# A change to a kernel

A Trainium2 kernel in raw Bass. Each change is traced through the code before it is run; then its result is given, and at the end why.

## The inputs

From the reference program:

~~~python
kernel_name = 'mk_adaln_ffn_d2_seqx_r4_f4bc80'
~~~

The reference program's inputs, by name, type and shape:

~~~text
x: float32 [32, 256, 256]
cond_8: float32 [32, 8]
L0_cond_W_up: float32 [8, 512, 256]
L0_cond_b_up: float32 [8, 512]
L0_cond_W_gate: float32 [8, 512, 256]
L0_cond_b_gate: float32 [8, 512]
L0_cond_W_down: float32 [8, 256, 512]
L0_cond_b_down: float32 [8, 256]
L0_ffn_attn_norm_w: float32 [256]
L0_ffn_ffn_norm_w: float32 [256]
L0_ffn_wq: float32 [256, 256]
L0_ffn_wk: float32 [64, 256]
L0_ffn_wv: float32 [64, 256]
L0_ffn_wo: float32 [256, 256]
L0_ffn_gate_w: float32 [8, 256]
L0_ffn_expert_w: float32 [8, 256, 256]
L1_cond_W_base: float32 [256, 256]
L1_cond_b_base: float32 [256]
L1_cond_As: float32 [8, 16, 256]
L1_cond_Bs: float32 [8, 256, 16]
L1_ffn_gate_w: float32 [16, 256]
L1_ffn_Wg: float32 [16, 512, 256]
L1_ffn_Wu: float32 [16, 512, 256]
L1_ffn_Wd: float32 [16, 256, 512]
L1_ffn_Ws_g: float32 [512, 256]
L1_ffn_Ws_u: float32 [512, 256]
L1_ffn_Ws_d: float32 [256, 512]
~~~

## The kernel

This version passes the check below. Parts that the changes do not touch are left out, as marked.

~~~python
from contextlib import ExitStack
import concourse.bass as bass
from concourse import mybir
F32 = mybir.dt.float32
F32R = mybir.dt.float32r
BF16 = mybir.dt.bfloat16
SP, PE = mybir.EngineType.SP, mybir.EngineType.PE
U32 = mybir.dt.uint32
ALU = mybir.AluOpType
ACT = mybir.ActivationFunctionType
AX_X = mybir.AxisListType.X
P = 128
B, S, D = 32, 256, 256
TT = S // P
# ... lines 15 to 18 left out
def until(engine, semaphore, value):
    if not (isinstance(value, int) and value <= 0):
        engine.wait_ge(semaphore, value)
# ... lines 22 to 25 left out
def rolled(engine, first, body, last, written_out=1):
# ... lines 27 to 37 left out
    engine.nop(nofuse=True)
# ... lines 39 to 43 left out
NH, NKV, HD = 16, 4, 16
G = NH // NKV
VW = NKV * HD
HALF = 2 * HD
QB = G // 2
class AttentionConstants:
# ... lines 50 to 52 left out
    def __init__(self, nc, ctx, sem):
        def sb(name, shape, dt=F32):
            return ctx.enter_context(nc.sbuf_tensor(name, shape, dt))
# ... lines 56 to 62 stand in the diff
        self.wqk_raw = sb("wqk_raw", [P, KT, QB + 1, P])
        self.wqk_hi = sb("wqk_hi", [P, KT, QB + 1, P], F32R)
        self.wqk_lo = sb("wqk_lo", [P, KT, QB + 1, P], F32R)
        self.wv_raw = sb("wv_raw", [P, KT, VW])
        self.wv = sb("wv", [P, KT, 2 * VW], F32R)
        self.wo_raw = sb("wo_raw", [P, KT, D])
# ... lines 69 to 74 left out
        self.earlier = sb("earlier", [P, P], BF16)
# ... lines 76 to 80 left out
        self.own_row = sb("own_row", [P, EM])
# ... lines 82 to 88 stand in the diff
        def sb(name, shape, dt=F32):
            return ctx.enter_context(nc.sbuf_tensor(name, shape, dt))
# ... lines 91 to 146 left out
        def _(sp):
            sp.dma_start(cond_sb[:], cond).then_inc(cond_in, 16)
            def load_x(j, par):
# ... lines 150 to 153 left out
                sp.dma_start(x_raw[par][:], x_t[bass.ds(i, 1)].rearrange("b p k s -> (b p) k s")).then_inc(x_in[par], 16)
# ... lines 155 to 161 stand in the diff
                return sp.value_load(expert_row[0:1, bass.ds(i, 1)], min_val=0, max_val=E0 - 1)
# ... lines 163 to 198 left out
                front.load(sp, b)
# ... lines 200 to 207 stand in the diff
        def _(act):
# ... lines 209 to 242 left out
            def first_ug_high():
                act.wait_ge(ug_in[0], 16)
                for n in range(PARTS):
                    nc.scalar.activation(part_of_ug(ug_hi[0][:], n), part_of_ug(ug_raw[0][:, 0:UG], n), ACT.Copy).then_inc(ug_hi_done if n == PARTS - 1 else ug_part_hi, 1)
                nc.scalar.activation(ug_bias[0][:], ug_raw[0][:, UG:UG + 2 * HT0], ACT.Copy).then_inc(ug_hi_done, 1)
            def weights_high(n):
# ... lines 249 to 255 stand in the diff
                elif n in (2, 4):
                    t = n // 2 - 1
                    act.wait_ge(at.w_hi_done, 1)
# ... lines 259 to 270 left out
            def body(j, par, has_prev, has_next):
# ... lines 272 to 288 left out
                    front.square_sums(act, 1)
# ... lines 290 to 296 stand in the diff
            def store(j, par):
# ... lines 298 to 309 left out
        def _(dve):
# ... lines 311 to 389 left out
            def body(j, par, has_prev, has_next):
# ... lines 391 to 406 left out
                    front.mean_squares(dve, 1)
# ... lines 408 to 414 stand in the diff
        @block.tensor
# ... lines 416 to 476 left out
EM = 8
# ... lines 478 to 481 left out
EARLY = 96
# ... lines 483 to 487 left out
class Front:
    BATCHES = 2
    def __init__(self, nc, ctx, bank_ctx, sem, at, c0):
        def sb(name, shape, dt=F32):
            return ctx.enter_context(nc.sbuf_tensor(name, shape, dt))
        self.nc, self.at, self.c0 = nc, at, c0
        self.minus_half = sb("at_minus_half", [P, 2 * TT])
        self.c0n = [sb(f"c0n{p}", [P, TT, D]) for p in range(2)]
# ... lines 496 to 498 left out
        self.rstd = sb("rstd", [P, TT])
# ... lines 500 to 508 stand in the diff
        self.c0_out = [sem(f"c0_out{p}") for p in range(2)]
# ... lines 510 to 514 left out
        self.normed_done = sem("normed_done")
        self.norm_t_done = sem("at_norm_t_done")
# ... lines 517 to 532 stand in the diff
    def square_sums(self, act, b):
# ... lines 534 to 564 left out
    def keys_values(self, pe):
        at, nt_hi, nt_lo = self.at, self.nt_hi, self.nt_lo
# ... lines 567 to 569 left out
        for t in range(TT):
            toks = slice(t * P, (t + 1) * P)
            out = self.piece_b[:, S + t * 2 * VW:S + (t + 1) * 2 * VW]
# ... lines 573 to 600 stand in the diff
    nc.tensor.matmul(out[:, 0:width], lo[:, 0, toks], weights[:, 0, 0:width], start=False, stop=False)
def beside_last(nc, out, width, rows, toks, weights):
# ... lines 603 to 605 left out
def attention_phase(nc, sem, c0, at, front, x, sums, sorted_rows, results, routes, shared, we_source, later_weights, shared_sources, ended):
    with ExitStack() as ctx:
        def sb(name, shape, dt=F32):
            return ctx.enter_context(nc.sbuf_tensor(name, shape, dt))
        def bank(name):
# ... lines 611 to 628 stand in the diff
        ot_sb = [sb(f"ot_sb{q}", [P, G, P]) for q in range(2)]
        rinv = [sb(f"rinv{q}", [P, G, NKV]) for q in range(2)]
# ... lines 631 to 650 left out
        row = sb("row", [P, 2 * TT, 2])
        nothing = sb("nothing", [P, 2 * TT, 2])
# ... lines 653 to 659 left out
        jump = sb("jump", [P, EM])
# ... lines 661 to 668 left out
        tile_expert, tile_digit, tile_skip = (over[0:1].rearrange("p e n -> p (e n)")[:, n * TILES0:(n + 1) * TILES0] for n in range(3))
# ... lines 670 to 674 left out
# ... lines 675 to 681 stand in the diff
        done_sb = [normed[:], c0n[0][:], c0n[1][:], weights_diag0[:, 0, :].rearrange("p (c d) -> p c d", c=2)]
        turned = [ring[n].rearrange("p (c k s) -> p c k s", c=2, k=KT) for n in (2, 3, 4)]
        product = [ring[n].rearrange("p (c d) -> p c d", c=2) for n in (5, 0, 1)]
        set_done = sem("at_set_done")
# ... lines 686 to 695 left out
        max_t_done = sem("max_t_done")
# ... lines 697 to 699 left out
# ... lines 700 to 705 stand in the diff
# ... lines 706 to 718 left out
        list_a_step = sem("list_a_step")
# ... lines 720 to 732 left out
        FIRST, START, LAST = -3, -1, B - 1
        LIST_A, LIST_B, MOVES = 20, 27, 39
        WE_PARTS = 8
        PICKS, ROWS = 17, 4
        def later(i, n):
            return i[0], i[1] + n
        def exists(b):
            return not isinstance(b[0], int) or 0 <= 4 * b[0] + b[1] < B
        def times(a, b, c):
            return (4 * a) * b[0] + (a * b[1] + c)
# ... lines 743 to 755 left out
        def slot(round_, g):
            return ring[(4 * round_ + g) % SLOTS]
        def slot_pair(round_, h):
            return ring_pairs[(2 * round_ + h) % (SLOTS // 2)]
        def no_more_than(value, most):
            return min(value, most) if isinstance(value, int) else value
# ... lines 762 to 779 left out
        def _(sp):
            def load_to_add(b):
# ... lines 782 to 788 left out
# ... lines 789 to 798 stand in the diff
                sp.dma_start(sums[bass.ds(times(1, b, 0), 1)].rearrange("b p t d -> (b p) t d"), x_sb[b[1] % 4][:]).then_inc(sum_out[b[1] % 4], 16)
# ... lines 800 to 804 left out
            def load_later(n):
                if n < WE_PARTS:
                    sp.dma_start(part_of(routes.we, n), part_of(we_source, n)).then_inc(routes.we_in, 16)
                else:
                    dst, src, arrived = later_weights[n - WE_PARTS]
                    sp.dma_start(dst[:], src).then_inc(arrived, 16)
            def load_rows(s):
                if s == 0:
                    sp.wait_ge(turned_done[NKV - 1], 3 * (B - 1))
# ... lines 814 to 820 stand in the diff
# ... lines 821 to 830 left out
            def body(i):
# ... lines 832 to 842 left out
                if exists(later(i, 4)):
                    front.load(sp, i[1] + 4)
# ... lines 845 to 851 stand in the diff
# ... lines 852 to 877 left out
        def _(pool):
# ... lines 879 to 900 left out
            def body(i):
# ... lines 902 to 911 left out
                if exists(later(i, -5)):
                    scatter(later(i, -5), 1)
# ... lines 914 to 923 stand in the diff
# ... lines 924 to 964 left out
        def _(act):
# ... lines 966 to 983 left out
            def h_high(i):
                act.wait_ge(h_t_done, times(1, i, -1))
                nc.scalar.activation(ht_hi[:].rearrange("p k s -> p (k s)"), piece_b[:], ACT.Copy).then_inc(ht_hi_done, 1)
            def out_high(i):
                act.wait_ge(out_t_done, times(1, i, 0))
# ... lines 989 to 995 stand in the diff
# ... lines 996 to 1009 left out
                if has:
# ... lines 1011 to 1026 stand in the diff
                    out_high(i)
                if has:
                    empty_values(i, 0)
                for part in weight_parts(i):
                    act.wait_ge(routes.we_in, 16 * WE_PARTS)
                    nc.scalar.activation(part_of(routes.we_hi, part), part_of(routes.we, part), ACT.Copy,
                                         scale=at.norm2[:, part // 4:part // 4 + 1]).then_inc(we_hi_done, 1)
# ... lines 1034 to 1066 left out
        def _(dve):
            def maxima(b, r, h):
                dve.wait_ge(scores_done, times(12, b, 4 * r + 2 * h + 2))
                banks, groups = slot_pair(2 * r + 1, h)[:], slice(2 * h, 2 * h + 2)
                if r < 2:
                    out, src = neg_max[1][:, groups, 2 * r:2 * r + 2], banks.rearrange("p g (j s) -> p g j s", j=2)
# ... lines 1073 to 1081 stand in the diff
                dve.wait_ge(heads_done, times(2, i, q - 1))
                nc.vector.reciprocal(rinv[q][:].unsqueeze(3), by_head()[:, :, :, HD:HD + 1]).then_inc(rinv_done, 1)
# ... lines 1084 to 1178 left out
            def over_tiles(t, n, g=0):
                return t[0:1, g:].rearrange("p g s -> p (g s)")[:, 0:n * EM].rearrange("p (t e) -> p t e", e=EM)
            def count_a():
# ... lines 1182 to 1188 left out
                dve.wait_ge(list_a_step, 3)
                nc.vector.tensor_tensor(tiles_to[:], upto, tiles_of[:].unsqueeze(1).broadcast_to([P, EM, EM]), ALU.mult).then_inc(list_a_step, 1)
                nc.vector.tensor_scalar(jump[:], tiles_of[:], -1.0, float(REGION_TILES), ALU.mult, ALU.add).then_inc(list_a_step, 1)
# ... lines 1192 to 1208 stand in the diff
                dve.wait_ge(list_a_step, 10)
                nc.vector.tensor_tensor(tile_row[:, 0:EARLY], tile_skip[:, 0:EARLY], index[:, 0:EARLY], ALU.add).then_inc(list_a_step, 1)
                dve.wait_ge(list_a_step, 11)
# ... lines 1212 to 1224 left out
            LATE = TILES0 - EARLY
# ... lines 1226 to 1305 left out
            def body(i):
# ... lines 1307 to 1359 left out
                    divide(i, 1)
# ... lines 1361 to 1367 stand in the diff
                    keep_logits(i)
# ... lines 1369 to 1376 left out
                if picks:
# ... lines 1378 to 1383 stand in the diff
                    keep_shares(m_pick)
# ... lines 1385 to 1475 left out
        def _(pe):
# ... lines 1477 to 1479 left out
            def scores(i, r):
                b = later(i, 1)
# ... lines 1482 to 1502 stand in the diff
                        rows = slice(32 * g, 32 * g + 32)
                        out = slot(2 * r + 1, g).rearrange("p (c s) -> p c s", s=keys)[:, :, q * P + 32 * n:(q + 1) * P]
                        last = nc.tensor.matmul(out, at.placeb[rows, n, :], at.maskb[rows, 0:len(heads_), 0:left_], start=False, stop=(n == NKV - 1))
                        if n == NKV - 1:
                            last.then_inc(scores_done, 1)
# ... lines 1508 to 1525 stand in the diff
                until(pe, b_free, per_b(name, i))
            def values(i, q):
# ... lines 1528 to 1533 left out
                else:
                    pe.wait_ge(kept_done, times(8, b, 8))
# ... lines 1536 to 1550 stand in the diff
                    last = nc.tensor.transpose(piece_a[:, j * P:(j + 1) * P], ot_sb[q][:, j, :], at.ident[:])
# ... lines 1552 to 1573 left out
            def queries(i, c):
                if c == 0:
                    take_a("q", i)
                front.queries(pe, c)
# ... lines 1578 to 1608 left out
            def body(i):
# ... lines 1610 to 1632 left out
                    heads(i, 1)
# ... lines 1634 to 1647 stand in the diff
                if has_before:
# ... lines 1649 to 1716 left out
class Routes:
    def __init__(self, nc, ctx, we_in):
        def sb(name, shape, dt=F32):
            return ctx.enter_context(nc.sbuf_tensor(name, shape, dt))
        self.we_in = we_in
        self.share = sb("share_all", [P, B * TT * 2])
        self.row = sb("row_all", [P, B * TT * 2])
# ... lines 1724 to 1733 left out
        def sb(name, shape, dt=F32):
            return ctx.enter_context(nc.sbuf_tensor(name, shape, dt))
# ... lines 1736 to 1738 left out
        self.gu_lo = sb("sh_gu_lo", [P, 2 * KT * H1], F32R)
# ... lines 1740 to 1742 left out
        self.cond = sb("lo_cond", [ER, B])
        self.a_hi = sb("a_hi", [ER, D], F32R)
        self.rw = sb("rw", [P, KT, 2 * E1], F32R)
        self.gu_hi = sb("sh_gu_hi", [P, 2 * KT * H1], F32R)
# ... lines 1747 to 1782 left out
        def sb(name, shape, dt=F32):
            return ctx.enter_context(nc.sbuf_tensor(name, shape, dt))
        def each(name):
            return [sem(f"tk_{name}{s}") for s in range(len(self.SETS))]
        self.nc, self.logits, self.slot_row, self.slot_weight = nc, logits, slot_row, slot_weight
# ... lines 1788 to 1796 left out
        self.at = sb("at", [P, GROUPS, CAP], U32)
        self.rows = sb("rows", [P, GROUPS, CAP])
        self.rows_t = sb("rows_t", [P, GROUPS, CAP])
        self.row0_in = sem("tk_row0_in")
        self.soft_step, self.expd_done, self.turned_done, self.work_set = each("soft_step"), each("expd_done"), each("turned_done"), each("work_set")
# ... lines 1802 to 1809 left out
        first, last = self.SETS[s]
# ... lines 1811 to 1837 left out
        first, last = self.SETS[s]
# ... lines 1839 to 1866 left out
        first, last = self.SETS[s]
# ... lines 1868 to 1886 left out
        self.toks = routes.we[:, 1, HT1 * D:2 * HT1 * D].rearrange("p (c d) -> p c d", d=D)
        self.gu_hi = routes.we_hi[:, 0, :]
        self.gu_lo = routes.we_hi[:, 1, :]
# ... lines 1890 to 1914 left out
    def gather(self, pool, c, toks, hs_rows, parts=range(4)):
# ... lines 1916 to 1923 left out
        def sb(name, shape, dt=F32):
            return ctx.enter_context(nc.sbuf_tensor(name, shape, dt))
# ... lines 1926 to 1930 left out
        gu_hi, gu_lo, dn_hi, dn_lo = shared.gu_hi, shared.gu_lo, shared.dn_hi, shared.dn_lo
# ... lines 1932 to 1957 left out
        down_ps = bank("sh_down_ps", [P, TT, D])
# ... lines 1959 to 2420 left out
def experts_phase(nc, sem, hs_rows, slot_row, slot_weight, w_gu, w_dn, first_expert, eo, ident, out_rows, out_out):
# ... lines 2422 to 2425 left out
    with ExitStack() as ctx:
        def sb(name, shape, dt=F32):
            return ctx.enter_context(nc.sbuf_tensor(name, shape, dt))
# ... lines 2429 to 2431 left out
        gu_hi = [first_expert.gu_hi, sb("gu_hi1", [P, GU], F32R)]
        gu_lo = [first_expert.gu_lo, sb("gu_lo1", [P, GU], F32R)]
# ... lines 2434 to 2438 left out
        toks = [first_expert.toks, sb("toks1", [P, CT, D])]
# ... lines 2440 to 2448 left out
        down_ps = [bank(f"ex_down_ps{n}", [P, 2, D]) for n in range(2)]
# ... lines 2450 to 2465 left out
        added = [sem(f"ex_added{c}") for c in range(2)]
# ... lines 2467 to 2496 left out
        def _(pool):
            def gather(j, par, c):
# ... lines 2499 to 2502 left out
                for n in range(CT):
                    at = row_get[par][:, CT * c + n:CT * c + n + 1]
                    nc.gpsimd.indirect_dma_start(out=toks[c][:, n, :], out_offset=None, in_=hs_rows,
                                                 in_offset=bass.IndirectOffsetOnAxis(ap=at, axis=0)).then_inc(toks_in[c], 16)
            def add(j, par, c):
                e = 2 * j + par
                until(pool, added[c], 16 * CT * e)
                for n in range(CT):
                    pool.wait_ge(eo_done, CT * (2 * e + c) + n + 1)
# ... lines 2512 to 2518 stand in the diff
                    pool.wait_ge(out_out[n], 16 * last)
# ... lines 2520 to 2531 left out
        def _(act):
# ... lines 2533 to 2558 left out
            def weigh(j, par, c):
                e = 2 * j + par
                n = 2 * e + c
                act.wait_ge(put_set, 2 * e + 2)
# ... lines 2563 to 2569 stand in the diff
                dn_high(0, 0)
# ... lines 2571 to 2713 left out
def block_program(nc, t):
    with ExitStack() as ctx:
        def sem(name):
            return ctx.enter_context(nc.semaphore(name))
        def scratch(name, shape, dt=F32):
            return nc.dram_tensor(name, shape, dt).ap()
        c0 = scratch("c0", [B, P, TT, D])
# ... lines 2721 to 2724 left out
        hs = scratch("hs", [B, S, D])
        rows = "b s d -> (b s) d"
        moe_w_in, expert_gu_in, expert_d_in = (sem(n) for n in ("moe_w_in", "expert_gu_in", "expert_d_in"))
        at = AttentionConstants(nc, ctx, sem)
        passing, passing_later = [], []
        def passing_sem(name):
            passing.append(nc.alloc_semaphore(name))
            return passing[-1]
        def passing_later_sem(name):
            passing_later.append(nc.alloc_semaphore(name))
# ... lines 2735 to 2741 stand in the diff
        slot_row = ctx.enter_context(nc.sbuf_tensor("slot_row", [P, GROUPS, CAP], U32))
        slot_weight = ctx.enter_context(nc.sbuf_tensor("slot_weight", [P, GROUPS, CAP], F32))
        out_out = [sem(f"sh_out_out{n}") for n in range(3)]
        with ExitStack() as weights_ctx:
            routes.hold_weights(nc, weights_ctx)
            shared = SharedWeights(nc, weights_ctx, sem)
# ... lines 2748 to 2751 left out
# ... lines 2752 to 2758 stand in the diff
    def by_rows(w):
        w = np.swapaxes(w, -1, -2)
# ... lines 2761 to 2767 left out
    L0, F0, C1, F1 = "L0_cond_", "L0_ffn_", "L1_cond_", "L1_ffn_"
    eye = np.eye(P, dtype=np.float32)
# ... lines 2770 to 2776 stand in the diff
        "w_ug": np.concatenate([by_rows(a[L0 + "W_up"]), by_rows(a[L0 + "W_gate"]),
                                by_slice(a[L0 + "b_up"]), by_slice(a[L0 + "b_gate"])], 2),
        "w_dn": np.concatenate([by_rows(a[L0 + "W_down"]), np.broadcast_to(a[L0 + "b_down"][:, None], (E0, P, D))], 2),
        "cond": a["cond_8"],
# ... lines 2781 to 2787 stand in the diff
        "moe_w": by_rows(a[F0 + "expert_w"].reshape(EM * D, D)).reshape(P, KT, EM * D),
        "cond_er": np.repeat(a["cond_8"].T, ER // E0, axis=0),
# ... lines 2790 to 2823 left out
~~~

## The check

Each version is built for the chip and then run in the instruction-level simulator with its race detector on. The run must end, and the outputs must be finite and agree with the reference within bounds. A version can fail by a data race, a semaphore race, a deadlock, NaN or inf, wrong values, a read of memory that it has not written, or a refusal by the build. The simulator fills memory that was never written with NaN and refuses most reads of bytes that still belong to an earlier tile. The race detector takes semaphore waits and drains, with what follows from them, as order. Queue order serves between TensorE's matmuls and transposes, except in the row-tile case below; on another engine it does not order a compute instruction's write after an earlier compute instruction's read, whatever the distance. It also counts as data races, when nothing orders them, two engines on one PSUM bank and 32-partition quadrant, reads included; two matmuls from different row tiles of one tiling mode into one bank and quadrant; and two Pool instructions in which different Q7 cores both read or both write the same 16 partitions, the cores being counted from each operand's start partition. A wait on an engine's compute instruction covers its earlier compute instructions. Most reads of SBUF or PSUM bytes last written under another tensor's name are refused, padding included.

## Change 1, to the kernel above

~~~diff
--- before.py
+++ after.py
@@ -56,7 +56,7 @@
         self.ident = sb("at_ident", [P, P])
         self.placeb = sb("at_placeb", [P, NKV, P], BF16)
         self.mask = sb("at_mask", [P, P])
-        self.one_rows = sb("one_rows", [P, 1])
+        self.k_rows = sb("k_rows", [P, 4])
         self.maskb = sb("maskb", [P, G, P], BF16)
         self.norm = sb("at_norm", [P, KT])
         self.norm_q = sb("at_norm_q", [P, KT])
@@ -82,7 +82,7 @@
         self.const_in = sem("at_const_in")
         self.w_hi_done = sem("at_w_hi_done")
         self.w_lo_done = sem("at_w_lo_done")
-def cond_ffn_phase(nc, sem, x_t, w_ug, w_dn, cond, c0, at, front, norm_w, w_qk, one_rows, w_v, w_o, ident_in, mask_in, place_in, route_consts):
+def cond_ffn_phase(nc, sem, x_t, w_ug, w_dn, cond, c0, at, front, norm_w, w_qk, k_rows, w_v, w_o, ident_in, mask_in, place_in, route_consts):
     UG = 2 * KT * H0
     DN = HT0 * D
     with ExitStack() as ctx:
@@ -155,7 +155,7 @@
             load_x(0, 0)
             sp.wait_ge(cond_max, 6)
             def load_constants():
-                for dst, src in ((at.wqk_raw, w_qk), (at.one_rows, one_rows), (at.wv_raw, w_v), (at.wo_raw, w_o), (at.norm, norm_w), (at.ident, ident_in), (at.mask, mask_in), (front.q_t[1][:, 0:2, :], place_in),
+                for dst, src in ((at.wqk_raw, w_qk), (at.k_rows, k_rows), (at.wv_raw, w_v), (at.wo_raw, w_o), (at.norm, norm_w), (at.ident, ident_in), (at.mask, mask_in), (front.normed, place_in),
                                  *zip((at.norm2, at.gate_raw, at.earlier_raw, at.iota, at.region, at.rules, at.tile_index, at.own_row), route_consts)):
                     sp.dma_start(dst[:], src).then_inc(at.const_in, 16)
             def picked(i):
@@ -200,8 +200,9 @@
             for j in range(PAIRS - WRITTEN_OUT, PAIRS):
                 load_pair(j)
             load_down(PAIRS - 1, 1)
+            sp.wait_ge(front.q_lo_done, 1)
             sp.wait_ge(front.a_free, 1)
-            front.move_odd_heads(sp, 0, front.q_t[0])
+            front.move_heads(sp, front.q_t[:])
             sp.wait_ge(c0_done, B)
             sp.dma_start(c0[B - 1:B].rearrange("b p t d -> (b p) t d"), c0_sb[1][:]).then_inc(c0_last, 16)
         @block.scalar
@@ -249,7 +250,7 @@
                 if n == 0:
                     act.wait_ge(at.const_in, 16 * at.LOADS)
                     nc.scalar.activation(at.norm_q[:], at.norm[:], ACT.Copy, scale=HD ** -0.5).then_inc(at.w_hi_done, 1)
-                    nc.scalar.activation(at.placeb[:].rearrange("p n c -> p (n c)"), front.q_t[1][:, 0:2, :].rearrange("p j s -> p (j s)"), ACT.Copy).then_inc(at.w_hi_done, 1)
+                    nc.scalar.activation(at.placeb[:].rearrange("p n c -> p (n c)"), front.normed[:].rearrange("p t d -> p (t d)"), ACT.Copy).then_inc(at.w_hi_done, 1)
                 elif n == 1:
                     nc.scalar.activation(at.maskb[:], at.mask[:].unsqueeze(1).broadcast_to([P, G, P]), ACT.Copy).then_inc(at.w_hi_done, 1)
                     nc.scalar.activation(at.earlier[:], at.earlier_raw[:], ACT.Copy).then_inc(at.w_hi_done, 1)
@@ -290,7 +291,9 @@
                 elif is_at(j, par, 29):
                     front.norm_high(act, 0)
                 elif is_at(j, par, 30):
-                    front.keep_q(act, 0, front.q_t[0])
+                    front.keep_k(act, 0, front.k_t)
+                    for c in range(QB):
+                        front.keep_q(act, 0, front.q_t, c)
             rolled(act, first, body, lambda: None, WRITTEN_OUT)
         @block.gpsimd
         def _(pool):
@@ -408,7 +411,9 @@
                 elif is_at(j, par, 29):
                     front.norm_low(dve, 0)
                 elif is_at(j, par, 30):
-                    front.keep_kv(dve, 0, front.k_t[0], front.v[0])
+                    front.keep_kv(dve, 0, front.k_t, front.v)
+                    for c in range(QB):
+                        front.low_q(dve, 0, front.q_t, c)
             def last():
                 finish(PAIRS - 1, 1)
             rolled(dve, first, body, last, WRITTEN_OUT)
@@ -500,9 +505,9 @@
         self.normed = sb("normed", [P, TT, D])
         self.nt_hi = sb("nt_hi", [P, KT, S], F32R)
         self.nt_lo = sb("nt_lo", [P, KT, S], F32R)
-        self.q_t = [sb(f"q_t{n}", [P, G, S]) for n in range(self.BATCHES)]
-        self.k_t = [sb(f"k_t{n}", [P, S]) for n in range(self.BATCHES)]
-        self.v = [sb(f"v{n}", [P, TT, NKV, 32]) for n in range(self.BATCHES)]
+        self.q_t = sb("q_t0", [P, 2, G, S], F32R)
+        self.k_t = sb("k_t0", [P, 3, S], F32R)
+        self.v = sb("v0", [P, TT, NKV, 32])
         self.piece_a = bank_ctx.enter_context(nc.psum_tensor("piece_a", [P, 512], F32))
         self.piece_b = bank_ctx.enter_context(nc.psum_tensor("piece_b", [P, 512], F32))
         self.set_done = sem("front_set_done")
@@ -517,16 +522,18 @@
         self.nt_hi_done = sem("nt_hi_done")
         self.kv_done = sem("kv_done")
         self.queries_done = sem("queries_done")
-        self.odd_heads_in = [sem(f"odd_heads_in{p}") for p in range(2)]
+        self.k_hi_done = sem("k_hi_done")
+        self.k_odd_done = sem("k_odd_done")
+        self.q_hi_done = sem("q_hi_done")
+        self.q_lo_done = sem("q_lo_done")
+        self.heads_in = sem("heads_in")
         self.a_free = sem("a_free")
         self.b_free = sem("b_free")
     def set(self, pool):
         self.nc.gpsimd.memset(self.minus_half[:], -0.5).then_inc(self.set_done, 1)
-        for v in self.v:
-            self.nc.gpsimd.memset(v[:], 0.0).then_inc(self.set_done, 1)
-        pool.wait_ge(self.set_done, 1 + self.BATCHES)
-        for v in self.v:
-            self.nc.gpsimd.memset(v[:, :, :, HD:HD + 1], 1.0).then_inc(self.set_done, 1)
+        self.nc.gpsimd.memset(self.v[:], 0.0).then_inc(self.set_done, 1)
+        pool.wait_ge(self.set_done, 2)
+        self.nc.gpsimd.memset(self.v[:, :, :, HD:HD + 1], 1.0).then_inc(self.set_done, 1)
     def load(self, sp, b):
         until(sp, self.normed_done, 2 * b - 2)
         sp.dma_start(self.c0n[b % 2][:], self.c0[b:b + 1].rearrange("b p t d -> (b p) t d")).then_inc(self.c0n_in[b % 2], 16)
@@ -573,28 +580,44 @@
             beside(self.nc, out, VW, (nt_hi, nt_lo), toks, at.wv, True)
             last = beside_last(self.nc, out, VW, (nt_hi, nt_lo), toks, at.wv)
         last.then_inc(self.kv_done, 1)
+    def keep_k(self, act, b, k_t):
+        act.wait_ge(self.kv_done, b + 1)
+        rows = self.at.k_rows
+        self.nc.scalar.activation(k_t[:, 1, :], self.piece_b[:, 0:S], ACT.Copy).then_inc(self.k_hi_done, 1)
+        self.nc.scalar.activation(k_t[:, 0, :], self.piece_b[:, 0:S], ACT.Identity, bias=rows[:, 0:1], scale=rows[:, 1:2]).then_inc(self.k_hi_done, 1)
     def keep_kv(self, dve, b, k_t, v):
         if b == 0:
-            dve.wait_ge(self.set_done, 1 + 2 * self.BATCHES)
+            dve.wait_ge(self.set_done, 3)
         dve.wait_ge(self.kv_done, b + 1)
-        self.nc.vector.tensor_scalar(k_t[:], self.piece_b[:, 0:S], self.at.one_rows[:], None, ALU.add)
         both = self.piece_b[:, S:512].rearrange("p (t a g d) -> p t g d a", t=TT, a=2, g=NKV)
         for t in range(TT):
-            part = self.nc.vector.tensor_reduce(v[:, t, :, 0:HD], both[:, t], AX_X, ALU.add)
-        part.then_inc(self.b_free, 1)
+            self.nc.vector.tensor_reduce(v[:, t, :, 0:HD], both[:, t], AX_X, ALU.add)
+        dve.wait_ge(self.k_hi_done, 2 * b + 2)
+        rows, high = self.at.k_rows, k_t[:, 1, :].bitcast(F32)
+        self.nc.vector.scalar_tensor_tensor(out=k_t[:, 2, :], in0=high, scalar=rows[:, 3:4], in1=self.piece_b[:, 0:S], op0=ALU.mult, op1=ALU.add).then_inc(self.k_odd_done, 1)
+        dve.wait_ge(self.k_odd_done, b + 1)
+        self.nc.vector.scalar_tensor_tensor(out=k_t[:, 1, :], in0=high, scalar=rows[:, 2:3], in1=self.piece_b[:, 0:S], op0=ALU.mult, op1=ALU.add).then_inc(self.b_free, 1)
     def queries(self, pe, c):
         at = self.at
         for k in range(KT):
             last = exact_product(self.nc, self.piece_a[:, c * S:(c + 1) * S], (at.wqk_hi[:, k, c, :], at.wqk_lo[:, k, c, :]),
                                  (self.nt_hi[:, k, :], self.nt_lo[:, k, :]), k == 0, k == KT - 1)
-        if c == QB - 1:
-            last.then_inc(self.queries_done, 1)
-    def keep_q(self, act, b, q_t):
-        act.wait_ge(self.queries_done, b + 1)
-        self.nc.scalar.activation(q_t[:, 0:G:2, :], self.piece_a[:].rearrange("p (j s) -> p j s", j=2), ACT.Copy).then_inc(self.a_free, 1)
-    def move_odd_heads(self, sp, b, q_t):
+        last.then_inc(self.queries_done, 1)
+    def keep_q(self, act, b, q_t, c):
+        act.wait_ge(self.queries_done, QB * b + c + 1)
+        self.nc.scalar.activation(q_t[:, 0, 2 * c, :], self.piece_a[:, c * S:(c + 1) * S], ACT.Copy).then_inc(self.q_hi_done, 1)
+    def low_q(self, dve, b, q_t, c):
+        dve.wait_ge(self.q_hi_done, QB * b + c + 1)
+        whole = self.piece_a[:, c * S:(c + 1) * S].unsqueeze(1).broadcast_to([P, 2, S])
+        high = q_t[:, 0, 2 * c, :].bitcast(F32).unsqueeze(1).broadcast_to([P, 2, S])
+        self.nc.vector.tensor_tensor(q_t[:, 1, 2 * c:2 * c + 2, :], whole, high, ALU.subtract).then_inc(self.a_free if c == QB - 1 else self.q_lo_done, 1)
+    def move_heads(self, sp, q_t):
+        q_t = q_t.bitcast(F32)
         for g in range(NKV):
-            sp.dma_start(q_t[32 * g:32 * g + HD, 1:G:2, :], q_t[32 * g + HD:32 * g + HALF, 0:G:2, :]).then_inc(self.odd_heads_in[b % 2], 16)
+            even, odd = slice(32 * g, 32 * g + HD), slice(32 * g + HD, 32 * g + HALF)
+            for rest in range(2):
+                sp.dma_start(q_t[even, rest, 1:G:2, :], q_t[odd, 0, 0:G:2, :]).then_inc(self.heads_in, 16)
+            sp.dma_start(q_t[odd, 1, 0:G:2, :], q_t[even, 0, 0:G:2, :]).then_inc(self.heads_in, 16)
 def beside(nc, out, width, rows, toks, weights, start):
     hi, lo = rows
     nc.tensor.matmul(out, hi[:, 0, toks], weights[:, 0, :], start=start, stop=False)
@@ -611,18 +634,19 @@
             return ctx.enter_context(nc.psum_tensor(name, [P, 512], F32))
         zeros = sb("zeros", [P, D])
         minus_half, c0n, squares, normed, nt_hi, nt_lo = front.minus_half, front.c0n, front.squares, front.normed, front.nt_hi, front.nt_lo
-        piece_a, piece_b, a_free, b_free, normed_done, odd_heads_in = front.piece_a, front.piece_b, front.a_free, front.b_free, front.normed_done, front.odd_heads_in
+        piece_a, piece_b, a_free, b_free, normed_done = front.piece_a, front.piece_b, front.a_free, front.b_free, front.normed_done
         c0r = [sb(f"c0r{p}", [P, TT, D]) for p in range(2)]
         x_sb = [sb(f"x_sb{n}", [P, TT, D]) for n in range(4)]
         squares2 = sb("squares2", [P, D])
         ssq2 = [sb(f"ssq2_{p}", [P, 2 * TT]) for p in range(2)]
         msq2 = sb("msq2", [P, 2 * TT])
         rstd2 = [sb(f"rstd2_{p}", [P, 2 * TT]) for p in range(2)]
-        q_t = front.q_t + [sb(f"q_t{n}", [P, G, S]) for n in range(Front.BATCHES, 4)]
-        k_t = front.k_t + [sb(f"k_t{n}", [P, S]) for n in range(Front.BATCHES, 4)]
-        v = front.v + [sb(f"v{n}", [P, TT, NKV, 32]) for n in range(Front.BATCHES, 4)]
+        q_t = [front.q_t[:], sb("q_t1", [P, 2, G, S], F32R)[:], shared.gu_lo[:].rearrange("p (h j s) -> p h j s", h=2, j=G)]
+        k_t = [front.k_t[:]] + [shared.gu_hi[:, n * 3 * S:(n + 1) * 3 * S].rearrange("p (h s) -> p h s", h=3) for n in range(2)]
+        v = [front.v] + [sb(f"v{n}", [P, TT, NKV, 32]) for n in range(1, 3)]
         neg_max = [sb(f"neg_max{q}", [P, NKV, G]) for q in range(2)]
-        shift = [sb(f"shift{q}", [NH, P]) for q in range(2)]
+        max_parts = [sb(f"max_parts{q}", [P, 2, NH], F32R) for q in range(2)]
+        shift = [sb(f"shift{q}", [2 * NH, P], F32R) for q in range(2)]
         weights_diag1 = [sb(f"weights_diag1_{p}", [P, NKV, G * P]) for p in range(2)]
         weights_diag0 = sb("weights_diag0", [P, NKV, G * P])
         weights_full = sb("weights_full", [P, NKV, G * P])
@@ -675,7 +699,7 @@
         t_more_lo = sb("t_more_lo", [P, 2, KT, P], F32R)
         ring_pairs = [ctx.enter_context(nc.psum_tensor(f"ring{n}", [P, 2, 512], F32)) for n in range(SLOTS // 2)]
         ring = [ring_pairs[n // 2][:, n % 2, :] for n in range(SLOTS)]
-        rows_sb = [q_t[n // 2][:, 2 * (n % 2):2 * (n % 2) + 2, :] for n in range(8)]
+        rows_sb = [q_t[n // 4][:, (n // 2) % 2, 2 * (n % 2):2 * (n % 2) + 2, :].bitcast(F32) for n in range(8)]
         t_hi, t_lo = ([first[:].rearrange("p k (c s) -> p c k s", c=2), rest[:].rearrange("p k c s -> p (k c s)")[:, 0:2 * KT * P].rearrange("p (c k s) -> p c k s", c=2, k=KT),
                        more[:]] for first, rest, more in ((nt_hi, at.wqk_hi, t_more_hi), (nt_lo, at.wqk_lo, t_more_lo)))
         shared.hold_raw(*(t[:].rearrange("p g s -> p (g s)") for t in (weights_diag1[0], weights_full)))
@@ -700,6 +724,8 @@
         ht_hi_done = sem("at_ht_hi_done")
         scores_done = sem("scores_done")
         max_done = sem("max_done")
+        max_hi_done = sem("max_hi_done")
+        max_parts_done = [sem(f"max_parts_done{q}") for q in range(2)]
         shift_in = [sem(f"shift_in{q}") for q in range(2)]
         turned_done = [sem(f"at_turned_done{g}") for g in range(NKV)]
         exp_done = sem("exp_done")
@@ -789,10 +815,12 @@
                 sp.dma_start(x_sb[n][:], x[bass.ds(times(1, b, 0), 1)].rearrange("b p t d -> (b p) t d")).then_inc(x_in[n], 16)
             def move_shift(b, q):
                 sp.wait_ge(b_free, per_b(f"shift_q{q}", later(b, -q)) + 1)
-                sp.dma_start(q_t[b[1] % 4][HD:P:32, :, q * P:(q + 1) * P], shift[q][:]).then_inc(shift_in[q], 16)
-            def move_odd_heads(i):
+                for h in range(2):
+                    sp.dma_start(q_t[b[1] % 3].bitcast(F32)[HD + h:P:32, 0, :, q * P:(q + 1) * P], shift[q][h * NH:(h + 1) * NH, :].bitcast(F32)).then_inc(shift_in[q], 16)
+            def move_heads(i):
+                sp.wait_ge(front.q_lo_done, i[1] + 3)
                 sp.wait_ge(a_free, per_a("q", i) + 1)
-                front.move_odd_heads(sp, i[1] + 2, q_t[(i[1] + 2) % 4])
+                front.move_heads(sp, q_t[(i[1] + 2) % 3])
             def store(b):
                 sp.wait_ge(sum_done, times(1, b, 1))
                 alone(sp)
@@ -814,7 +842,7 @@
                     sp.wait_ge(list_a_step, LIST_A)
                     for p in range(2):
                         sp.wait_ge(scattered[p], 64 * ((COUNTED + 1) // 2))
-                if s == 6:
+                if s == 4:
                     sp.wait_ge(turned_done[NKV - 1], 3 * B)
                 if s == EARLY_STEPS:
                     sp.wait_ge(list_b_step, LIST_B)
@@ -845,7 +873,7 @@
                 if exists(later(i, 1)):
                     move_shift(later(i, 1), 1)
                 if exists(later(i, 2)):
-                    move_odd_heads(i)
+                    move_heads(i)
                 if 0 <= i[1] - 4 < EM:
                     clear_spare_tile(i[1] - 4)
                 if 0 <= i[1] - 12 < WE_PARTS + len(later_weights):
@@ -914,10 +942,10 @@
                 if exists(later(i, -2)):
                     add_x(later(i, -2))
             nc.gpsimd.memset(zeros[:], 0.0).then_inc(zeros_set, 1)
-            for n in range(Front.BATCHES, 4):
+            for n in range(1, 3):
                 nc.gpsimd.memset(v[n][:], 0.0).then_inc(set_done, 1)
             pool.wait_ge(set_done, 2)
-            for n in range(Front.BATCHES, 4):
+            for n in range(1, 3):
                 nc.gpsimd.memset(v[n][:, :, :, HD:HD + 1], 1.0).then_inc(set_done, 1)
             pool.wait_ge(set_done, 4)
             over_batches(body)
@@ -989,7 +1017,7 @@
                 nc.scalar.activation(o_hi[:].rearrange("p k s -> p (k s)"), piece_b[:], ACT.Copy).then_inc(o_hi_done, 1)
             def keep_shift(i):
                 act.wait_ge(max_t_done, times(2, i, 3))
-                nc.scalar.activation(shift[1][:], piece_b[0:NH, 0:P], ACT.Copy).then_inc(b_free, 1)
+                nc.scalar.activation(shift[1][:], piece_b[0:2 * NH, 0:P], ACT.Copy).then_inc(b_free, 1)
             def body(i):
                 has, has_before, has_next = exists(i), exists(later(i, -1)), exists(later(i, 2))
                 has_h = exists(later(i, -2))
@@ -1011,16 +1039,18 @@
                     exps(i, 1, 1)
                 if has_h:
                     square_sums2(i, later(i, -2))
+                if has_next:
+                    front.keep_k(act, i[1] + 2, k_t[(i[1] + 2) % 3])
+                    front.keep_q(act, i[1] + 2, q_t[(i[1] + 2) % 3], 0)
+                    front.keep_q(act, i[1] + 2, q_t[(i[1] + 2) % 3], 1)
                 if has:
                     exps(i, 2, 0)
+                if exists(later(i, 1)):
+                    keep_shift(i)
                 if has:
                     exps(i, 2, 1)
-                if exists(later(i, 1)):
-                    keep_shift(i)
                 if even(i) and exists(later(i, -4)):
                     second_odds(later(i, -4))
-                if has_next:
-                    front.keep_q(act, i[1] + 2, q_t[(i[1] + 2) % 4])
                 if exists(later(i, 3)):
                     front.normalise(act, i[1] + 3)
                 if has_before:
@@ -1073,9 +1103,15 @@
                 else:
                     out, src = neg_max[0][:, groups, :], banks.rearrange("p g (j s) -> p g j s", j=G)
                 nc.vector.tensor_reduce(out, src, AX_X, ALU.max, negate=True).then_inc(max_done, 2)
+            def split_max(b, q):
+                dve.wait_ge(max_done, times(12, b, 8 if q else 12))
+                whole = neg_max[q][:].rearrange("p g j -> p (g j)")
+                nc.vector.tensor_copy(max_parts[q][:, 0, :], whole).then_inc(max_hi_done, 1)
+                dve.wait_ge(max_hi_done, times(2, b, 1 if q else 2))
+                nc.vector.tensor_tensor(max_parts[q][:, 1, :], whole, max_parts[q][:, 0, :].bitcast(F32), ALU.subtract).then_inc(max_parts_done[q], 1)
             def keep_shift(i):
                 dve.wait_ge(max_t_done, times(2, i, 2))
-                nc.vector.tensor_copy(shift[0][:], piece_b[0:NH, 0:P]).then_inc(b_free, 1)
+                nc.vector.tensor_copy(shift[0][:], piece_b[0:2 * NH, 0:P]).then_inc(b_free, 1)
             def by_head():
                 return piece_a[:].rearrange("p (j g c) -> p j g c", j=G, g=NKV)
             def inverse_sums(i, q):
@@ -1192,17 +1228,18 @@
                 dve.wait_ge(list_a_step, 4)
                 nc.vector.tensor_reduce(tiles_end[:], tiles_to[:], AX_X, ALU.add).then_inc(list_a_step, 1)
             def place_a(n):
-                passed, passed_jump = over_tiles(q_t[0], EARLY), over_tiles(q_t[1], EARLY)
+                passed = at.wqk_raw[0:1].rearrange("p k c s -> p (k c s)").rearrange("p (t e) -> p t e", e=EM)
                 if n == 0:
                     dve.wait_ge(list_a_step, 6)
                     nc.vector.tensor_tensor(passed, index[:, 0:EARLY].unsqueeze(2).broadcast_to([1, EARLY, EM]),
                                             tiles_end[0:1].unsqueeze(1).broadcast_to([1, EARLY, EM]), ALU.is_ge).then_inc(list_a_step, 1)
                     dve.wait_ge(list_a_step, 7)
-                    nc.vector.tensor_tensor(passed_jump, passed, jump[0:1].unsqueeze(1).broadcast_to([1, EARLY, EM]), ALU.mult).then_inc(list_a_step, 1)
+                    nc.vector.tensor_reduce(tile_expert[:, 0:EARLY], passed, AX_X, ALU.add).then_inc(list_a_step, 1)
                 else:
-                    nc.vector.tensor_reduce(tile_expert[:, 0:EARLY], passed, AX_X, ALU.add).then_inc(list_a_step, 1)
                     dve.wait_ge(list_a_step, 8)
-                    nc.vector.tensor_reduce(tile_skip[:, 0:EARLY], passed_jump, AX_X, ALU.add).then_inc(list_a_step, 1)
+                    nc.vector.tensor_tensor(passed, passed, jump[0:1].unsqueeze(1).broadcast_to([1, EARLY, EM]), ALU.mult).then_inc(list_a_step, 1)
+                    dve.wait_ge(list_a_step, 9)
+                    nc.vector.tensor_reduce(tile_skip[:, 0:EARLY], passed, AX_X, ALU.add).then_inc(list_a_step, 1)
             def words_a():
                 dve.wait_ge(list_a_step, 9)
                 nc.vector.tensor_tensor(tile_digit[:, 0:EARLY], tile_expert[:, 0:EARLY], digit[:, 0:EARLY], ALU.mult).then_inc(list_a_step, 1)
@@ -1361,7 +1398,12 @@
                 if has_scores:
                     maxima(s, 1, 1)
                 if has_next:
-                    front.keep_kv(dve, i[1] + 2, k_t[(i[1] + 2) % 4], v[(i[1] + 2) % 4])
+                    front.keep_kv(dve, i[1] + 2, k_t[(i[1] + 2) % 3], v[(i[1] + 2) % 3])
+                if has_scores:
+                    split_max(s, 1)
+                if has_next:
+                    front.low_q(dve, i[1] + 2, q_t[(i[1] + 2) % 3], 0)
+                    front.low_q(dve, i[1] + 2, q_t[(i[1] + 2) % 3], 1)
                 if picks:
                     advance_rows(i)
                 if has_h:
@@ -1378,6 +1420,7 @@
                     first_share(m_pick)
                 if has_scores:
                     maxima(s, 2, 1)
+                    split_max(s, 0)
                 if picks:
                     scaled_odds(m_pick)
                 if picks:
@@ -1482,21 +1525,22 @@
                 if r == 0:
                     ring_free(times(12, i, 12), times(12, i, 2))
                     until(pe, b_free, per_b("kv", later(i, -1)) + 1)
-                    pe.wait_ge(odd_heads_in[(i[1] + 1) % 2], 16 * NKV * ((i[1] + 1) // 2 + 1))
+                    pe.wait_ge(front.heads_in, 48 * NKV * (i[1] + 2))
                 elif r == 1:
                     ring_free(times(12, i, 16), times(12, i, 4))
                 else:
                     ring_free(times(12, i, 20), times(12, i, 8))
-                n, q = b[1] % 4, 0 if r == 2 else 1
+                n, q = b[1] % 3, 0 if r == 2 else 1
                 keys = (q + 1) * P
                 heads_ = range(2 * r, 2 * r + 2) if q else range(G)
                 for c, j in enumerate(heads_):
-                    for g in range(NKV):
-                        rows = slice(32 * g, 32 * g + HD)
-                        if r and c == 0 and g >= 2:
-                            until(pe, exp_done, no_more_than(times(12, i, 4 * r + g - 1), 12 * B))
-                        nc.tensor.matmul(slot(2 * r + 1, g)[:, c * keys:(c + 1) * keys], q_t[n][rows, j, q * P:(q + 1) * P], k_t[n][rows, 0:keys],
-                                         start=(c == 0), stop=False)
+                    for rest in range(2):
+                        for g in range(NKV):
+                            rows = slice(32 * g, 32 * g + (HALF if rest else HD))
+                            if r and c == 0 and not rest and g == 2:
+                                until(pe, exp_done, no_more_than(times(12, i, 4 * r + 2), 12 * B))
+                            nc.tensor.matmul(slot(2 * r + 1, g)[:, c * keys:(c + 1) * keys], q_t[n][rows, rest, j, q * P:(q + 1) * P],
+                                             k_t[n][rows, 1 + j % 2 if rest else 0, 0:keys], start=(c == 0 and not rest), stop=False)
                 for n in range(NKV):
                     left_ = (NKV - n) * 32
                     for g in range(NKV):
@@ -1508,18 +1552,25 @@
             def turned_scores(i, r):
                 if r == 0:
                     ring_free(times(12, i, 10), times(12, i, 0))
-                    pe.wait_ge(shift_in[1], times(16, i, 16))
+                    pe.wait_ge(shift_in[1], times(32, i, 32))
                 elif r == 1:
                     ring_free(times(12, i, 14), times(12, i, 4))
-                    pe.wait_ge(shift_in[0], times(16, i, 16))
+                    pe.wait_ge(shift_in[0], times(32, i, 32))
                 else:
                     ring_free(times(12, i, 18), times(12, i, 8))
-                n = i[1] % 4
+                n = i[1] % 3
                 q, k = ((1, 1), (0, 0), (1, 0))[r]
+                toks, keys = slice(q * P, (q + 1) * P), slice(k * P, (k + 1) * P)
                 for g in range(NKV):
-                    rows = slice(32 * g, 32 * g + HD + 1)
-                    nc.tensor.matmul(slot(2 * r, g), k_t[n][rows, k * P:(k + 1) * P], q_t[n][rows, :, q * P:(q + 1) * P],
-                                     start=True, stop=True).then_inc(turned_done[g], 1)
+                    rows = slice(32 * g, 32 * g + HD + 2)
+                    nc.tensor.matmul(slot(2 * r, g), k_t[n][rows, 0, keys], q_t[n][rows, 0, :, toks], start=True, stop=False)
+                for odd in range(2):
+                    for g in range(NKV):
+                        rows = slice(32 * g, 32 * g + HALF)
+                        out = slot(2 * r, g).rearrange("p (j s) -> p j s", j=G)[:, odd:G:2, :]
+                        last = nc.tensor.matmul(out, k_t[n][rows, 1 + odd, keys], q_t[n][rows, 1, odd:G:2, toks], start=False, stop=(odd == 1))
+                        if odd:
+                            last.then_inc(turned_done[g], 1)
             def take_a(name, i):
                 until(pe, a_free, per_a(name, i))
             def take_b(name, i):
@@ -1536,15 +1587,15 @@
                     parts = ((weights_diag0, 0),)
                 for c, (tile, k) in enumerate(parts):
                     for g in range(NKV):
-                        last = nc.tensor.matmul(piece_a[32 * g:32 * g + 32, :], v[b[1] % 4][:, k, g, :], tile[:, g, :],
+                        last = nc.tensor.matmul(piece_a[32 * g:32 * g + 32, :], v[b[1] % 3][:, k, g, :], tile[:, g, :],
                                                 start=(c == 0), stop=(c == len(parts) - 1))
                         if c == len(parts) - 1:
                             last.then_inc(values_done[q], 1)
             def turn_max(i, q):
                 b = later(i, q)
                 take_b(f"shift_q{q}", i)
-                pe.wait_ge(max_done, times(12, b, 8 if q else 12))
-                nc.tensor.transpose(piece_b[0:NH, 0:P], neg_max[q][:].rearrange("p g j -> p (g j)"), at.ident[:]).then_inc(max_t_done, 1)
+                pe.wait_ge(max_parts_done[q], times(1, b, 1))
+                nc.tensor.transpose(piece_b[0:2 * NH, 0:P], max_parts[q][:].rearrange("p h n -> p (h n)").bitcast(F32), at.ident[:]).then_inc(max_t_done, 1)
             def heads(i, q):
                 take_a(f"heads_q{q}", i)
                 for j in range(G):
@@ -1634,14 +1685,13 @@
                 if has_next:
                     keys_values(i)
                     queries(i, 0)
+                    queries(i, 1)
                 if has:
                     turned_scores(i, 2)
                 if picks:
                     prefix(i)
                 if has_h:
                     gate(i, not picks)
-                if has_next:
-                    queries(i, 1)
                 if has_scores:
                     turn_max(i, 1)
                     scores(i, 2)
@@ -2512,7 +2562,7 @@
                     alone(pool)
                     at = row_put[par][:, CT * c + n:CT * c + n + 1]
                     nc.gpsimd.indirect_dma_start(out=out_rows, out_offset=bass.IndirectOffsetOnAxis(ap=at, axis=0),
-                                                 in_=eo[c][:, n, :], in_offset=None, compute_op=ALU.add).then_inc(added[c], 16)
+                                                 in_=eo[c][n], in_offset=None, compute_op=ALU.add).then_inc(added[c], 16)
             def first():
                 first_expert.gather(pool, 1, toks[1], hs_rows)
                 for n, last in enumerate((PAIRS, PAIRS - 1, 1)):
@@ -2563,7 +2613,7 @@
                 until(act, added[c], 16 * CT * e)
                 for m in range(CT):
                     act.wait_ge(down_done, 2 * n + m // 2 + 1)
-                    nc.scalar.activation(eo[c][:, m, :], down_ps[m // 2][:, m % 2, :], ACT.Copy,
+                    nc.scalar.activation(eo[c][m], down_ps[m // 2][:, m % 2, :], ACT.Copy,
                                          scale=weight_now[par][:, CT * c + m:CT * c + m + 1]).then_inc(eo_done, 1)
             def first():
                 xt_high(0, 0, 0)
@@ -2735,7 +2785,7 @@
             return passing_later[-1]
         front_banks = ExitStack()
         front = Front(nc, ctx, front_banks, passing_later_sem, at, c0)
-        cond_ffn_phase(nc, passing_sem, t["x_t"], t["w_ug"], t["w_dn"], t["cond"], c0, at, front, t["attn_norm_w"], t["w_qk"], t["one_rows"], t["w_v"], t["w_o"], t["ident"], t["causal"], t["place"],
+        cond_ffn_phase(nc, passing_sem, t["x_t"], t["w_ug"], t["w_dn"], t["cond"], c0, at, front, t["attn_norm_w"], t["w_qk"], t["k_rows"], t["w_v"], t["w_o"], t["ident"], t["causal"], t["place"],
                        [t[n] for n in ("ffn_norm_w", "moe_gate_w", "earlier", "expert_iota", "region", "rules", "tile_index", "own_row")])
         routes = Routes(nc, ctx, moe_w_in)
         logits = ctx.enter_context(nc.sbuf_tensor("route_logits", [P, TT, B * E1], F32))
@@ -2752,7 +2802,8 @@
             first_expert = FirstExpert(nc, weights_ctx, sem, routes, expert_gu_in, expert_d_in)
             lora_shared_phase(nc, sem, sums, results, routes, shared, x1, at.ident, hs, logits, t["out"], out_out, passing_later, slot_row, slot_weight, t["first_row"],
                               first_expert, ((first_expert.gu_raw, t["expert_gu"][0], expert_gu_in), (first_expert.dn_raw, t["expert_d"][0], expert_d_in)))
-            experts_phase(nc, sem, hs.rearrange(rows), slot_row, slot_weight, t["expert_gu"], t["expert_d"], first_expert, front.q_t, at.ident, t["out"].rearrange(rows), out_out)
+            rows_out = [tile[:, n, :] for tile in (front.c0n[0], front.c0n[1], front.normed, at.wo_raw) for n in range(2)]
+            experts_phase(nc, sem, hs.rearrange(rows), slot_row, slot_weight, t["expert_gu"], t["expert_d"], first_expert, (rows_out[0:4], rows_out[4:8]), at.ident, t["out"].rearrange(rows), out_out)
 def lay_out(inputs):
     import numpy as np
     a = {n: np.asarray(v) for n, v in inputs.items()}
@@ -2770,7 +2821,9 @@
     later = np.arange(P)[None, :] > np.arange(P)[:, None]
     q_rows = a[F0 + "wq"].reshape(NKV, QB, HALF, D).swapaxes(0, 1)
     k_rows = np.zeros((1, NKV, HALF, D), np.float32)
-    k_rows[0, :, 0:HD] = a[F0 + "wk"].reshape(NKV, HD, D)
+    for n in range(2):
+        k_rows[0, :, n * HD:(n + 1) * HD] = a[F0 + "wk"].reshape(NKV, HD, D)
+    row = np.arange(P) % HALF
     d = {
         "x_t": x.reshape(B, S, KT, P).transpose(0, 3, 2, 1),
         "x": x.reshape(B, TT, P, D).transpose(0, 2, 1, 3),
@@ -2781,7 +2834,7 @@
         "attn_norm_w": a[F0 + "attn_norm_w"].reshape(KT, P).T,
         "ffn_norm_w": a[F0 + "ffn_norm_w"].reshape(KT, P).T,
         "w_qk": by_rows(np.concatenate([q_rows, k_rows], 0).reshape(-1, D)).reshape(P, KT, QB + 1, P),
-        "one_rows": (np.arange(P) % HALF == HD).astype(np.float32).reshape(P, 1),
+        "k_rows": np.stack([(row // 2 == HD // 2), row < HD, -1.0 * (row >= HD), -1.0 * (row < HD)], 1).astype(np.float32),
         "w_v": by_rows(a[F0 + "wv"]).reshape(P, KT, VW),
         "w_o": by_rows(a[F0 + "wo"]).reshape(P, KT, D),
         "moe_gate_w": by_rows(a[F0 + "gate_w"]).reshape(P, KT, EM),
~~~

### Trace

1. Hunks, in order.
- `one_rows` [P,1] becomes `k_rows` [P,4]; the phase argument is renamed.
- `place_in` now lands in `front.normed`.
- SP in the first phase waits for `q_lo_done` 1 and `a_free` 1, then runs `move_heads`.
- `placeb` is copied from `normed`.
- ScalarE at step 30: `keep_k` (reads `piece_b`), then `keep_q` for c = 0, 1 (reads `piece_a`).
- VectorE at step 30: `keep_kv`, then `low_q` for c = 0, 1.
- `q_t` is F32R [P,2,G,S], `k_t` is F32R [P,3,S], one `v`.
- New semaphores: `k_hi_done`, `k_odd_done`, `q_hi_done`, `q_lo_done`, `heads_in`. `set_done` now ends at 3.
- `keep_k`, `keep_kv`, `queries`, `keep_q`, `low_q`, `move_heads` are rewritten; `queries_done` rises twice per batch.
- Attention buffers are three deep; `q_t[2]` lies in `gu_lo`, `k_t[1..2]` in `gu_hi`; new `max_parts`, `shift` [32,P].
- `rows_sb` is a view of `q_t[0..1]`; new `max_hi_done`, `max_parts_done`.
- `move_shift` issues two DMAs; `move_heads` waits; `s == 6` becomes `s == 4`; memsets cover `v[1..2]`.
- ScalarE body is reordered; `split_max` is added; `place_a` moves to `wqk_raw`; VectorE body is extended.
- `scores`, `turned_scores`, `values`, `turn_max` use F32R operands and `% 3`; `queries(i, 1)` moves up.
- `eo` becomes lists of views; the host layout duplicates the keys and builds `k_rows`.

2. Shapes at build. `normed` is [128,2,256], the same as the old `q_t[1][:, 0:2, :]`, and 512 elements match `placeb` (4 × 128). `wqk_raw[0:1]` with QB + 1 = 3 holds KT × 384 elements. `o_hi` flattened from "p k s" is copied from 512 columns, which gives KT = 2, so 768 / EM = 96 = EARLY. `q_t[2]` needs 2·KT·H1 = 2048 and `gu_hi` needs 1536 elements; H1 is defined in lines left out. The printed shapes agree.

3. Space. Old: four `q_t` 16 KiB, four `k_t` 4 KiB, four `v` 4 KiB. New: two own `q_t` 16 KiB, one `k_t` 3 KiB, three `v` 3 KiB, `max_parts` 2 × 128 B. The total falls, though the share owned by `Front` rises from 12 KiB to 12 KiB exactly (8 + 3 + 1), that is, not at all.

4. Operand legality. Each `scalar_tensor_tensor` has one PSUM input (`piece_b`), and an SBUF input and pointer scalar that both start at partition 0. `low_q` has one PSUM input. The DMAs use `bitcast(F32)` on both sides, so SP is asked for no cast. Matmul rows start at 32g with 16, 18 or 32 rows; each g writes its own `slot`, a separate bank. On rounding rules for F32R operands written by a DMA, and on F32R matmuls in row tiles, the Trainium skill does not say. No printed line shows a refusal.

5. Counts of the new semaphores. `set_done`: 1, 2, wait 2, then 3, and `keep_kv` waits 3. `queries_done` for b = 0 takes 1, 2 and `keep_q` waits 1, 2; b = 15 waits 31, 32; b = 31 waits 63, 64. `k_hi_done` gains 2 per batch and the wait is 2b + 2. `q_lo_done` gains 1 per batch; SP waits `i[1] + 3` = b + 1 for b = i + 2. `a_free` and `b_free` still gain one per use. `move_heads` issues 4 × 3 = 12 DMAs = 192 = `48 * NKV`; `scores(i, 0)` for batch i + 1 waits 192(i + 2): 192 at i = -1, 6144 at i = 30. `shift_in` gains 32 per batch and is awaited at 32b + 32. `max_hi_done`: q = 1 first (2b + 1), q = 0 second (2b + 2), matching the body order. All counts are reachable.

6. Bank `piece_b`, batch 0, first phase. `piece_b` is [P,512] F32, 2 KiB per partition, one bank. `keys_values` ends with `last.then_inc(self.kv_done, 1)`. ScalarE:
`act.wait_ge(self.kv_done, b + 1)`, then two activations that read `self.piece_b[:, 0:S]`.
VectorE:
`dve.wait_ge(self.kv_done, b + 1)`, then `tensor_reduce(v[:, t, :, 0:HD], both[:, t], ...)` with `both = self.piece_b[:, S:512]`, for t = 0, 1.
Does anything order the two readers? The wait `dve.wait_ge(self.k_hi_done, 2 * b + 2)` stands after the loop of reduces, so it covers only the two `scalar_tensor_tensor`. The reduces increment nothing, and `keep_k` waits on nothing from VectorE. Both streams are released by `kv_done` = 1. The surrounding lines of both bodies at step 30 are left out; the only signal of `keep_k` itself is `k_hi_done`. The Trainium skill, PSUM — Partial Sum Buffer, states that a ScalarE read and a VectorE read of one bank and quadrant collide even at disjoint columns, and the check counts this as a data race. Both read all 128 partitions. In the old code VectorE was the only reader after `kv_done`. The pair is unordered in batch 0, and the same functions repeat it for b = 1 to 31.

7. Bank `piece_a`. `queries` now increments after each c. `keep_q(c = 0)` waits `queries_done` ≥ 1 and reads columns 0:256 while TensorE runs `queries(pe, 1)` into columns 256:512 of the same bank. `take_a("q", i)` applies only `if c == 0`, so c = 1 has no wait. The old `keep_q` waited for the last c. This is a ScalarE read beside a TensorE write, unordered. Further, `low_q(c = 0)` waits `q_hi_done` ≥ 1 and reads `piece_a` while `keep_q(c = 1)` reads it on ScalarE: a third unordered pair.

8. `move_heads`. Sources are `q_t[.., 0, 0:G:2]`, written by `keep_q` and covered through `q_hi_done`, then `q_lo_done` and `a_free`. Destinations: even rows of heads 1 and 3 in both halves, odd rows of half 1 for heads 0 and 2. These are disjoint, and `low_q` wrote half 1 before the waits. The shift DMAs write rows 16 and 17 of half 0, which `move_heads` reads as source for the same batch. Shift follows `scores`, which waits `heads_in`, so that order holds.

9. Unwritten reads. Half 0 of heads 1 and 3 has rows 0:16 from the move and rows 16:18 from the shift; `turned_scores` reads `HD + 2` rows, all written. Half 1 is fully written by `low_q`. `k_t` planes 0 to 2 are each written over all partitions. The second `scalar_tensor_tensor` overwrites plane 1 after the wait on `k_odd_done`, which closes its write after read.

10. Remaining places. `place_a` steps run 7, 8, 9, 10 with a wait before each, the same total as before. `split_max` rewrites `max_parts[q]` only after maxima of a later batch, whose `scores_done` follows the previous transpose on TensorE. When `gu_hi` and `gu_lo` receive their weights, and what guards `normed` against the `placeb` copy, lies in lines left out. The `eo` views are written under their own names by `weigh` before `add` reads them.

11. Weighing. No printed line forces a build refusal or a hang. Steps 6 and 7 give unordered accesses by two engines to one PSUM bank, on every schedule, already for batch 0 in the first phase. The `piece_b` pair (`keep_k` against the reduces of `keep_kv`) or the `piece_a` pair (`keep_q` against the second `queries`) should be reported first, ahead of any aliasing or value fault in the attention phase. The forecast is a data race, with a refusal over F32R operands as the lesser possibility.

Verdict before the run: it fails with a data race (chance of passing: 6 in 100).

### Result

The version failed with a data race.

~~~text
PsumBankConflict: PSUM bank conflict (core 0): Activation READ(piece_a) and the earlier PE WRITE(piece_a) both use PSUM bank 0, partitions 0-31, and nothing orders them: the earlier instruction is PE instruction #2214 and engine Activation is only synchronized with PE instructions through #2208.
Prior Instruction I-3348 :  PE Matmult out=[dt.float32@piece_a_set+256:[[512, 128], [1, 256]]] in=[dt.float32r@nt_hi_set+256:[[512, 128], [1, 256]], dt.float32r@wqk_hi_set+512:[[768, 128], [1, 128]]] start_tensor_calc=False stop_tensor_calc=True tile_size=(128, 128) tile_position=(0, 0)  update:S[queries_done]++1
Current Instruction I-1368 : ACT Activation wait:S[queries_done]>=1 out=[dt.float32r@q_t0_set:[[2048, 128], [1, 256]]] in=[dt.float32@piece_a_set:[[512, 128], [1, 256]], 0, 1, 0] func=ActivationFunctionType.Copy  update:S[q_hi_done]++1
~~~

## Trying a fix

Step 7 found it: I-1368 is keep_q for c = 0, released by queries_done at 1 (PE #2208); I-3348, PE #2214, ends the second product. Both piece_a waits now count QB per batch, which also separates low_q from keep_q; step 6's piece_b wait moves ahead of the reduces.

~~~diff
--- before.py
+++ after.py
@@ -590,8 +590,8 @@
             dve.wait_ge(self.set_done, 3)
         dve.wait_ge(self.kv_done, b + 1)
+        dve.wait_ge(self.k_hi_done, 2 * b + 2)
         both = self.piece_b[:, S:512].rearrange("p (t a g d) -> p t g d a", t=TT, a=2, g=NKV)
         for t in range(TT):
             self.nc.vector.tensor_reduce(v[:, t, :, 0:HD], both[:, t], AX_X, ALU.add)
-        dve.wait_ge(self.k_hi_done, 2 * b + 2)
         rows, high = self.at.k_rows, k_t[:, 1, :].bitcast(F32)
         self.nc.vector.scalar_tensor_tensor(out=k_t[:, 2, :], in0=high, scalar=rows[:, 3:4], in1=self.piece_b[:, 0:S], op0=ALU.mult, op1=ALU.add).then_inc(self.k_odd_done, 1)
@@ -605,8 +605,8 @@
         last.then_inc(self.queries_done, 1)
     def keep_q(self, act, b, q_t, c):
-        act.wait_ge(self.queries_done, QB * b + c + 1)
+        act.wait_ge(self.queries_done, QB * (b + 1))
         self.nc.scalar.activation(q_t[:, 0, 2 * c, :], self.piece_a[:, c * S:(c + 1) * S], ACT.Copy).then_inc(self.q_hi_done, 1)
     def low_q(self, dve, b, q_t, c):
-        dve.wait_ge(self.q_hi_done, QB * b + c + 1)
+        dve.wait_ge(self.q_hi_done, QB * (b + 1))
         whole = self.piece_a[:, c * S:(c + 1) * S].unsqueeze(1).broadcast_to([P, 2, S])
         high = q_t[:, 0, 2 * c, :].bitcast(F32).unsqueeze(1).broadcast_to([P, 2, S])
~~~

TensorE finishes both products before ScalarE reads piece_a, and VectorE reads either bank only after ScalarE's copies. Batch 0 waits for 2 and 2, batch 31 for 64 and 64, all reached. TensorE's two queries calls stand together in the printed attention body, so no new cycle appears. The aliases of gu_hi, gu_lo and normed remain the main risk, since the lines that order them are left out. Chance of passing: 77 in 100.

The patched version passed the check.

The pass confirms that the patched waits suffice in the simulator; the patched version was not run on a chip. The patch cures the fault. It gives up the overlap of the first copy with the second `queries` product, of `low_q` with `keep_q`, and of the reduces with `keep_k`. No run tested the `piece_b` hunk or the new wait of `low_q` alone, so the need of each rests on the code and not on a run. For the first phase, whose TensorE calls are left out, the claim that no new cycle appears rests on the pass.

## Why change 1 failed

`piece_a` is [P, 512] F32, 2 KiB per partition, one PSUM bank. Before the change, `if c == QB - 1:` in `queries` held the increment back until both products were complete.

The check counts two unordered engines on one bank and quadrant as a race. The Trainium skill, PSUM — Partial Sum Buffer, agrees: disjoint columns still collide, with status 1004 and wrong reads. On a chip the fault shows when the two accesses overlap in time.

The trace in hindsight. Step 7 decided it. Step 1 is loose where it lists `values` and `turn_max` among the users of F32R operands and `% 3`: `values` takes only the `% 3`, and `turn_max` has no `% 3` and bitcasts its input to F32. It also calls `keep_k` and `low_q` rewritten, while the diff adds them as new functions.

Step 7 cited `take_a("q", i)` from the attention phase, while the reported wait of 1 is batch 0, whose TensorE calls in the first phase are left out. Step 6 also rested partly on left-out lines; the message does not name its `piece_b` pair. Step 11 left open which pair came first: it was `piece_a`.

The build accepted the F32R operands doubted in step 4. The patched version's pass settles the aliasing doubts of step 10 for the simulator only.

To carry over. When a change splits a completion semaphore so that a consumer starts on part of a PSUM tile, or adds a second reading engine, check whether the parts share a 2 KiB bank and quadrant. If they do, every two accesses by different engines to that bank and quadrant must be ordered, whichever columns they touch.
